# A change to a kernel

A Trainium2 kernel in raw Bass. Each change is traced through the code before it is run; then its result is given, and at the end why.

## The inputs

From the reference program:

~~~python
kernel_name = 'mk_macaron_d1_jaxref_r8_ff24c4'
~~~

The reference program's inputs, by name, type and shape:

~~~text
L0_attn_hidden_states: float32 [1, 2048, 256]
L0_attn_in_proj_w: float32 [256, 1344]
L0_attn_conv_w: float32 [768, 4]
L0_attn_conv_b: float32 [768]
L0_attn_A_log: float32 [64]
L0_attn_D: float32 [64]
L0_attn_dt_bias: float32 [64]
L0_attn_norm_w: float32 [512]
L0_attn_out_proj_w: float32 [512, 256]
L0_ffn_lut: float32 [16]
L0_ffn_gate_idx: int32 [688, 256]
L0_ffn_up_idx: int32 [688, 256]
L0_ffn_down_idx: int32 [256, 688]
~~~

## The kernel

This version passes the check below. Parts that the changes do not touch are left out, as marked.

~~~python
import math
from contextlib import ExitStack
import concourse.bass as bass
from concourse import mybir
F32 = mybir.dt.float32
F32R = mybir.dt.float32r
BF16 = mybir.dt.bfloat16
I32 = mybir.dt.int32
ALU = mybir.AluOpType
ACT = mybir.ActivationFunctionType
P = 128
L = 2048
HID = 256
KC = HID // P
TILES = L // P
GT = 4
GROUPS = TILES // GT
GN = GT * P
FF = 688
FCH = 6
FLAST = FF - 5 * P
LUT = 16
INTER = 512
HEADS = 64
PD = INTER // HEADS
NS = 128
KCONV = 4
CONV = INTER + 2 * NS
PROJ = 2 * INTER + 2 * NS + HEADS
PCH = 11
XCH = CONV // P
Q = 32
NB = P // Q
PARTS = 3
# ... lines 35 to 38 left out
HG = 16
# ... lines 40 to 45 left out
def split_mm(pe, out, w_hi, w_lo, x_hi, x_lo, start, stop):
    pe.matmul(out, w_hi, x_hi, start=start, stop=False)
    pe.matmul(out, w_hi, x_lo, start=False, stop=False)
    return pe.matmul(out, w_lo, x_hi, start=False, stop=stop)
def build_masks(pool, T, built):
    m_seg, m_end, m_row, tri, below = T["m_seg"], T["m_end"], T["m_row"], T["tri"], T["below"]
    pool.memset(m_end[:, :, :], 1.0).then_inc(built, 1)
    pool.memset(m_row[:, :, :, :], 1.0).then_inc(built, 1)
    pool.memset(tri[:, :], 1.0).then_inc(built, 1)
    pool.wait_ge(built, 3)
    n = 3
    for b in range(NB):
        r = slice(Q * b, Q * b + Q)
        pool.affine_select(out=tri[r, :], in_=tri[r, :], compare_op=ALU.is_ge, fill=0.0, base=0, pattern=[[1, Q]],
                           channel_multiplier=-1).then_inc(built, 1)
        pool.wait_ge(built, n + 1)
        n += 1
    K = PARTS * Q
    pool.tensor_scalar(below[:, :], tri[:, :], -1.0, 1.0, ALU.mult, ALU.add).then_inc(built, 1)
    pool.wait_ge(built, n + 1)
    pool.tensor_tensor(m_seg[:, :, :], tri[0:K, :].unsqueeze(2).broadcast_to([K, Q, Q]),
                       below[0:K, :].unsqueeze(1).broadcast_to([K, Q, Q]), ALU.mult).then_inc(built, 1)
    n += 2
    ends = m_end[:, 0:NB, :]
    pool.affine_select(out=ends, in_=ends, compare_op=ALU.is_gt, fill=0.0, base=0, pattern=[[0, NB], [-1, P]],
                       channel_multiplier=1).then_inc(built, 1)
    pool.wait_ge(built, n + 1)
    pool.affine_select(out=ends, in_=ends, compare_op=ALU.is_gt, fill=0.0, base=Q, pattern=[[Q, NB], [0, P]],
                       channel_multiplier=-1).then_inc(built, 1)
    pool.wait_ge(built, n + 2)
    rows = m_row[:, :, :, :]
    pool.affine_select(out=rows, in_=rows, compare_op=ALU.is_ge, fill=0.0, base=0, pattern=[[0, 2], [Q, NB], [1, Q]],
                       channel_multiplier=-1).then_inc(built, 1)
    pool.wait_ge(built, n + 3)
    block_rows = m_row[:, 0, :, :]
    pool.affine_select(out=block_rows, in_=block_rows, compare_op=ALU.is_ge, fill=0.0, base=0,
                       pattern=[[-Q, NB], [0, Q]], channel_multiplier=1).then_inc(built, 1)
# ... lines 83 to 89 left out
def build_front(nc, T, A, norm):
    with ExitStack() as ctx:
        sb = lambda n, s, d=F32: ctx.enter_context(nc.sbuf_tensor(n, s, d))
        ps = lambda n, s: ctx.enter_context(nc.psum_tensor(n, s, F32))
        sem = lambda n: ctx.enter_context(nc.semaphore(n))
# ... lines 95 to 112 left out
        bank = ((gate[0][:, :], gate[1][:, :], up[0][:, :]), (up[1][:, :], flat(down[0]), flat(down[1])))
        vec_in, x0_in, x_in, win_in, wout_in, *gu_in = map(sem, (
            "vec_in", "x0_in", "x_in", "win_in", "wout_in", "gu_in0", "gu_in1", "gu_in2", "gu_in3"))
        dn_in, ident_ok, half_ok, entry_ok, zeroed, hz, two_ok, lut_ok, table_ok = map(sem, (
            "dn_in", "ident_ok", "half_ok", "entry_ok", "zeroed", "hz", "two_ok", "lut_ok", "table_ok"))
        mask_ok, amask_ok, used_ok, aused_ok, evac_ok, split_hi, wout_s = map(sem, (
            "mask_ok", "amask_ok", "used_ok", "aused_ok", "evac_ok", "split_hi", "wout_s"))
        gate_ok, up_ok, silu_ok, h_ok, h_hi, h_lo, down_ok, res_ok, stored = map(sem, (
            "gate_ok", "up_ok", "silu_ok", "h_ok", "h_hi", "h_lo", "down_ok", "res_ok", "stored"))
        win, wout, wgu, wd, x_res = T["win"], T["wout"], T["wgu"], T["wd"], T["x_res"]
# ... lines 123 to 135 left out
        def _(sp):
# ... lines 137 to 139 left out
            sp.dma_start(T["x_res"][:, 0:GT, :], x_in_dram[:, 0:GT, :]).then_inc(x0_in, 16)
# ... lines 141 to 143 left out
            sp.dma_start(T["x_res"][:, GT:, :], x_in_dram[:, GT:, :]).then_inc(x_in, 16)
# ... lines 145 to 196 left out
        def _(dve):
# ... lines 198 to 240 left out
            for g in range(GROUPS):
# ... lines 242 to 266 left out
                for j in range(GT // 2):
                    dve.wait_ge(down_ok, g * (GT // 2) + j + 1)
                    xt = x_res[:, g * GT + 2 * j:g * GT + 2 * j + 2, :].rearrange("p t c -> p (t c)")
                    dve.scalar_tensor_tensor(xt, flat(down[j]), 0.5, xt, ALU.mult, ALU.add).then_inc(res_ok, 1)
        @block.scalar
        def _(act):
# ... lines 273 to 287 left out
            def evac(unit):
                act.wait_ge(aused_ok, unit + 1)
                for hl in range(2):
                    half = slice(H64 * hl, H64 * hl + H64)
                    if unit < QTR:
                        r = slice(H64 * (unit % 2), H64 * (unit % 2) + H64)
                        for b, cols in columns(unit):
                            ins = act.activation(wgu[r, hl, unit // 2, :, :].rearrange("p c n -> p (c n)")[:, cols],
                                                 b[half, 0:cols.stop - cols.start], ACT.Copy)
                    else:
                        d = unit - QTR
                        for e in range(2 if d < FCH - 1 else 2 - hl):
                            at = HID * e if d < FCH - 1 else 0
                            ins = act.activation(wd[H64 * e:H64 * e + H64, hl, d, :], down_bank(d)[half, at:at + HID], ACT.Copy)
                ins.then_inc(evac_ok, 1)
# ... lines 303 to 318 left out
            for g in range(GROUPS):
                for c in range(FCH):
                    r = rows(c)
                    act.wait_ge(gate_ok, g * FCH + c + 1)
                    act.activation(sg[c % 2][0:r, :], gate[c % 2][0:r, :], ACT.Silu).then_inc(silu_ok, 1)
# ... lines 324 to 326 left out
                    act.activation(hT[0:r, 0, c, :], h[0:r, :], ACT.Copy).then_inc(h_hi, 1)
# ... lines 328 to 337 left out
                    if g == 2 and c == 4:
                        act.wait_ge(wout_s, 4)
                        act.activation(wout[:, 0, :, :], wout_raw[:, :, :], ACT.Copy).then_inc(split_hi, 1)
                norm.act_hi(act, g + 1)
        @block.tensor
        def _(pe):
            x_hi, x_lo = norm.xT[:, 0], norm.xT[:, 1]
            def lookup(unit, first=0, last=PAIRS):
# ... lines 346 to 356 left out
                for p in (*range(1, PAIRS), 0)[first:last]:
# ... lines 358 to 364 left out
                    for b, cols in columns(unit):
                        ins = pe.matmul(b[:, 0:cols.stop - cols.start], table[:, p, :, :].rearrange("p a c -> p (a c)"),
                                        mask[:, cols], start=p == 1, stop=p == 0)
                    ins.then_inc(used_ok if p else aused_ok, 1)
# ... lines 369 to 375 left out
            for g in range(GROUPS):
                for c in range(FCH):
# ... lines 378 to 382 left out
                    for dst, wc, done in parts:
                        for kc in range(KC):
                            if wc == 0:
                                norm.pe_ready(pe, g, kc)
                            last = split_mm(pe, dst[:, :], wgu[:, 0, kc, wc, :], wgu[:, 1, kc, wc, :],
                                            x_hi[:, kc, norm.tokens(g)], x_lo[:, kc, norm.tokens(g)],
                                            kc == 0, kc == KC - 1)
                            if kc == KC - 1:
                                last.then_inc(done, 1)
# ... lines 392 to 403 left out
                for n, (j, t, chunks) in enumerate(parts):
                    if n < GT // 2 and g:
                        pe.wait_ge(res_ok, (g - 1) * (GT // 2) + j + 1)
                    tok = slice(P * (2 * j + t), P * (2 * j + t) + P)
                    for c in chunks:
                        if n == 0 or n == 2:
                            pe.wait_ge(h_lo, g * FCH + c + 1)
                        last = down_mm(pe, down[j][:, t, :], hT, wd, c, tok)
                    if t:
                        last.then_inc(down_ok, 1)
class Norm:
    def __init__(self, nc, ctx, T, tag, side="left", sems=None, banks=True):
        sb = lambda n, s, d=F32: ctx.enter_context(nc.sbuf_tensor(tag + n, s, d, side=side))
        sem = lambda n: (sems or ctx).enter_context(nc.semaphore(tag + n))
        self.T = T
# ... lines 419 to 425 left out
        self.pt = [ctx.enter_context(nc.psum_tensor(f"{tag}pt{k}", [P, GN], F32)) for k in range(KC)] if banks else None
        self.stat_ok, self.mv_ok, self.ve_ok, self.rstd_ok = map(sem, ("stat_ok", "mv_ok", "ve_ok", "rstd_ok"))
        self.xn_ok, self.pt_ok, self.hi_ok, self.lo_ok = map(sem, ("xn_ok", "pt_ok", "hi_ok", "lo_ok"))
        self.stat_seen = sem("stat_seen")
# ... lines 430 to 436 left out
    def dve_stats(self, dve, g):
        for t in range(GT):
            dve.bn_stats(self.stats[:, t, :], self.rows(g, t)).then_inc(self.stat_ok, 1)
        dve.wait_ge(self.stat_ok, (g + self.base) * GT + GT)
# ... lines 441 to 443 left out
        dve.wait_ge(self.mv_ok, (g + self.base) * GT + GT)
# ... lines 445 to 456 left out
    def pe_transpose(self, pe, g):
        pe.wait_ge(self.xn_ok, (g + self.base) * GT + GT)
        pe.wait_ge(self.lo_ok, (g + self.base) * KC + KC)
        for kc in range(KC):
            for t in range(GT):
                last = pe.transpose(self.pt[kc][:, P * t:P * t + P], self.xn[:, t, P * kc:P * kc + P],
                                    self.T["ident"][:, :])
        last.then_inc(self.pt_ok, 1)
    def act_hi(self, act, g):
        act.wait_ge(self.pt_ok, g + self.base + 2)
        for kc in range(KC):
            act.activation(self.xT[:, 0, kc, self.tokens(g)], self.pt[kc][:, :], ACT.Copy).then_inc(self.hi_ok, 1)
    def dve_lo(self, dve, g):
        for kc in range(KC):
            dve.wait_ge(self.hi_ok, (g + self.base) * KC + kc + 1)
# ... lines 472 to 475 left out
def build_in_proj(nc, T, norm):
    with ExitStack() as ctx:
        sb = lambda n, s, d=F32: ctx.enter_context(nc.sbuf_tensor(n, s, d))
        sem = lambda n: ctx.enter_context(nc.semaphore(n))
        norm.base = GROUPS
        HALO = KCONV - 1
        H = GN // 2
        HT = H // P
# ... lines 484 to 492 stand in the diff
        rest, rest_t = ln, ln.rearrange("p (t h) -> p t h", h=HEADS)
        raw = T["w"][:, 0:2, :].rearrange("p a t -> p (a t)")
        e = T["w"][:, 2:4, :].rearrange("p a t -> p (a t)")
# ... lines 496 to 502 stand in the diff
        def quarter(src, q):
            bank_q = src[q // 2][:, q % 2 * HT * P:q % 2 * HT * P + HT * P].rearrange("p (t c) -> p t c", t=HT)
            return bank_q.rearrange("p t (k h) -> p k t h", k=2)
# ... lines 506 to 517 stand in the diff
        @block.vector
        def _(dve):
            dve.tensor_scalar(cw[:, :, :], cw[:, :, :], MUP_X, None, ALU.mult).then_inc(w_ok, 1)
            dve.memset(pre[:, :, 0:HALO], 0.0).then_inc(carry_ok, XCH)
# ... lines 522 to 524 left out
            for g in range(GROUPS):
# ... lines 526 to 528 left out
                for n, x in enumerate(CONVS):
                    if not ahead and n == 0:
                        dve.wait_ge(eA_ok, 1)
                        dve.tensor_scalar(A_col[:, :], A_col[:, :], -1.0, None, ALU.mult).then_inc(A_ok, 1)
# ... lines 533 to 542 left out
                    if not ahead and n == 3:
                        dve.wait_ge(hi_ok, GROUPS)
                        for q in range(GROUPS):
                            dve.tensor_tensor(by_token(rest_t, q), quarter(norm.pt, q), by_token(ab[:, 0, :, :], q),
                                              ALU.subtract).then_inc(rest_ok, 1)
                    if not ahead and n == 4:
                        dve.wait_ge(hi_ok, GROUPS + 1)
                        dve.wait_ge(rest_ok, GROUPS)
                        dve.tensor_tensor(rest[:, :], rest[:, :], part(1), ALU.subtract).then_inc(rest_ok, 1)
                    dve.wait_ge(ev_ok, AT[g, 4 + x] + 1)
# ... lines 553 to 562 left out
        def _(pool):
            norm.pool_rstd(pool, LAST)
            for g in range(LAST):
                if g == 0:
                    pool.memset(T["xbd"][:, :, :, :], 0.0).then_inc(T["blank"], 1)
                for n, x in enumerate(CONVS):
                    pool.wait_ge(tap_ok, (g * XCH + n + 1) * HALO)
                    pool.tensor_copy(pre[:, x, 0:HALO], pre[:, x, GN:GN + HALO]).then_inc(carry_ok, 1)
            pool.wait_ge(tr_dt, 2)
            pool.memset(T["w"][:, :, :], 0.0).then_inc(T["blank"], 1)
        @block.scalar
        def _(act):
            act.wait_ge(w_ok, 1)
            def silu(g, n):
                act.wait_ge(tap_ok, (g * XCH + n + 1) * HALO)
                dst = conv_out(g, CONVS[n])
                act.activation(dst, dst, ACT.Silu).then_inc(silu_ok, 1)
            def evac(g, c):
                n = AT[g, c]
                act.wait_ge(mm_ok, n + 1)
                src = bank[n % 4][:, :]
                if c < 4:
                    act.activation(zs[:, g, c, :], src, ACT.Silu, scale=MUP_Z).then_inc(ev_ok, 1)
                elif c < 4 + XCH:
                    x = c - 4
                    act.wait_ge(carry_ok, g * XCH + CONVS.index(x) + 1 if g else XCH)
                    act.activation(pre[:, x, HALO:HALO + GN], src, ACT.Copy)
                    act.activation(conv_out(g, x), src.rearrange("p (t c) -> p t c", c=P), ACT.Identity,
                                   scale=cw[:, x, HALO:HALO + 1], bias=cb[:, x:x + 1]).then_inc(ev_ok, 1)
                else:
                    for k, r in halves:
                        act.activation(raw[r, H * g:H * g + H], src[r, H * k:H * k + H], ACT.Identity,
                                       bias=T["dt_b"][r, 0:1]).then_inc(raw_ok, 1)
                    act.wait_ge(raw_ok, 2 * g + 2)
# ... lines 597 to 646 stand in the diff
                sp.wait_ge(hi_ok, part + GROUPS)
                for b in range(NB):
                    sp.dma_start(T["abk"][Q * part:Q * part + Q, b, :, :], ab[Q * b:Q * b + Q, part, :, :]
                                 ).then_inc(T["abk_in"], 16)
        @block.tensor
        def _(pe):
            x_hi, x_lo = norm.xT[:, 0], norm.xT[:, 1]
            for n, (g, c) in enumerate(ORDER):
                if n >= 4:
                    pe.wait_ge(ev_ok, n - 3)
                for kc in range(KC):
                    if (g, c) in ((g, CONV_C[0]), (LAST, DT)):
                        norm.pe_ready(pe, g, kc)
                    ins = split_mm(pe, bank[n % 4][:, :], win[:, 0, kc, c, :], win[:, 1, kc, c, :],
                                   x_hi[:, kc, norm.tokens(g)], x_lo[:, kc, norm.tokens(g)], kc == 0, kc == KC - 1)
# ... lines 662 to 668 stand in the diff
                                           T["ident"][:, :])
                    ins.then_inc(tr_dt, 1)
                    pe.wait_ge(by_head, 1)
                    pe.wait_ge(norm.lo_ok, 2 * GROUPS * KC + KC)
                    for t in range(GROUPS * HT):
# ... lines 674 to 679 stand in the diff
        ps = lambda n, s: ctx.enter_context(nc.psum_tensor(n, s, F32))
        sem = lambda n: ctx.enter_context(nc.semaphore(n))
# ... lines 682 to 690 stand in the diff
        bg = [sb(f"bg_{b}", [P, 2 * P + Q]) for b in range(2)]
        gs = [sb(f"gs_{b}", [P, Q]) for b in range(2)]
        tmp, y, yf, sq, u = (sb(n, [P, INTER]) for n in ("tmp", "y", "yf", "sq", "u"))
        ssum = sb("ssum", [P, 2, P])
# ... lines 695 to 706 stand in the diff
            "gate_ok", "up_ok", "silu_ok", "h_ok", "h_hi", "h_lo", "down_ok", "sum_ok"))
        hT, h, sg, wgu, wd = T["f2_hT"], T["f2_h"], (T["f2_sg0"], T["f2_sg1"]), T["wgu"], T["wd"]
        norm.pt = [t[:, :, :].rearrange("p a c -> p (a c)") for t in seg]
        gate, up = (BG[:, :], XB[:, :]), (new[:, :], prior[:, :])
        down = (intra[:, :, :, :].rearrange("p b h d -> p (b h d)"), yo[:, :])
        LAST = TILES - 1
# ... lines 713 to 719 stand in the diff
                eng.wait_ge(s[name], value)
        def steps():
            for c in range(TILES + 2):
                yield c, c - 1, c - 2, c < TILES, 0 <= c - 1 < TILES, c >= 2
        def heads(ap):
            return ap.rearrange("p (h d) -> p h d", d=PD)
# ... lines 726 to 728 left out
        def _(sp):
            sp.wait_ge(s["yf_ok"], 4 * 12)
            sp.wait_ge(s["from_ok"], 12)
            for name in ("wgu", "wd"):
                chip = T[name][tuple([slice(None)] * len(T[name].shape))].bitcast(F32)
# ... lines 734 to 736 left out
            for g in range(GROUPS):
                sp.wait_ge(sum_ok, (g + 1) * (GT // 2))
                sp.dma_start(dst[:, g * GT:g * GT + GT, :], x_res[:, g * GT:g * GT + GT, :]).then_inc(stored, 16)
            sp.wait_ge(stored, 16 * GROUPS)
        @block.tensor
        def _(pe):
            def segments(a, n):
# ... lines 744 to 748 left out
                if n == 0:
                    for i in range(NB + 1):
                        for part in range(PARTS):
                            ins = pe.matmul(out[:, i, :], T["m_end"][:, i, :], ab[:, part, a, :], start=part == 0,
                                            stop=part == PARTS - 1)
                else:
                    for i in range(IU):
                        for b in range(NB):
                            ins = pe.matmul(out[Q * b:Q * b + Q, i, :], T["m_seg"][:, IU * (n - 1) + i, :],
# ... lines 758 to 763 stand in the diff
                elif c:
                    wait(pe, "t2_ok", TILES)
                    wait(pe, "y1_ok", TILES)
                else:
                    pe.wait_ge(loaded, 32)
                    wait(pe, "bgs_ok", TILES)
                    wait(pe, "state_ok", TILES)
                parts = [(gate[c % 2], c, gate_ok), (up[c % 2], 5 + c, up_ok)] if c < FCH - 1 \
                    else [(gate[c % 2], GUC - 1, gate_ok)]
                for bank, wc, done in parts:
                    for kc in range(KC):
                        if wc == 0:
                            norm.pe_ready(pe, g, kc)
                        last = split_mm(pe, bank, wgu[:, 0, kc, wc, :], wgu[:, 1, kc, wc, :],
                                        x_hi[:, kc, norm.tokens(g)], x_lo[:, kc, norm.tokens(g)], kc == 0, kc == KC - 1)
                    last.then_inc(done, 1)
            def product(g):
# ... lines 781 to 783 left out
                if g == 0:
                    pe.wait_ge(hz, 1)
                    wait(pe, "y_ok", TILES)
                    wait(pe, "res_ok", TILES)
                for n, (j, t, chunks) in enumerate(parts):
                    if n < GT // 2 and g:
                        pe.wait_ge(sum_ok, (g - 1) * (GT // 2) + j + 1)
                    tok = slice(P * (2 * j + t), P * (2 * j + t) + P)
                    for c in chunks:
                        if n == 0 or n == 2:
                            pe.wait_ge(h_lo, g * FCH + c + 1)
                        last = down_mm(pe, down[j][:, HID * t:HID * t + HID], hT, wd, c, tok)
# ... lines 796 to 806 stand in the diff
                    wait(pe, "bgs_ok", a)
                    pe.transpose(BG[:, 0:P], cv[:, a, 4, :], T["ident"][:, :])
                    pe.matmul(BG[:, P:2 * P], cv[:, a, 4, :], cv[:, a, 5, :], start=True, stop=True)
                    for b in range(NB):
                        r = slice(Q * b, Q * b + Q)
                        ins = pe.matmul(BG[r, 2 * P:2 * P + Q], cv[:, a, 4, r], cv[:, a, 5, r], start=True, stop=True)
                    ins.then_inc(s["bg_ok"], 1)
                    segments(a, 0)
                if do_z:
                    if z == LAST:
                        hidden(0, 1)
                    wait(pe, "y_ok", z + 1)
                    wait(pe, "res_ok", z)
                    for b in range(NB):
                        ins = pe.transpose(yo[:, P * b:P * b + P], y[:, P * b:P * b + P], T["ident"][:, :])
                    ins.then_inc(s["ytr_ok"], 1)
                    if z == LAST:
# ... lines 824 to 841 stand in the diff
                    wait(pe, "state_ok", b_ + 1)
                    for b in range(NB):
                        for g in range(4):
                            ins = pe.matmul(XB[Q * g:Q * g + Q, P * b:P * b + P], cv[:, b_, 5, Q * b:Q * b + Q],
                                            state[b_ % 2][:, P * g:P * g + P], start=True, stop=True)
                    ins.then_inc(s["from_ok"], 1)
                    wait(pe, "w_ok", NB * (b_ + 1) if b_ < LAST else NB * LAST + NB - 1)
                    wait(pe, "y1_ok", b_)
                    for b in range(1, NB):
                        for g in range(4):
                            ins = pe.matmul(prior[Q * g:Q * g + Q, P * b:P * b + P],
                                            bg[b_ % 2][:, P + Q * b:P + Q * b + Q], w[:, b - 1, P * g:P * g + P],
                                            start=True, stop=True)
                    ins.then_inc(s["prior_ok"], 1)
                    if b_ < LAST:
                        pe.matmul(new[:, :], bg[b_ % 2][:, 0:P], w[:, NB - 1, :], start=True, stop=True
                                  ).then_inc(s["new_ok"], 1)
                    else:
                        wait(pe, "m_ok", (UNITS - 1) * TILES)
# ... lines 861 to 888 stand in the diff
                for c in range(0 if g else 4, FCH):
                    hidden(g, c)
                if g < GROUPS - 1:
                    norm.pe_transpose(pe, g + 1)
                product(g)
        @block.scalar
        def _(act):
            def decays(a, n):
# ... lines 897 to 900 left out
                else:
                    wait(act, "w_ok", NB * (a - 1))
                    wait(act, "tmp_ok", a - 1)
                    act.activation(ends[a % 2][:, :].rearrange("p (n h) -> p n h", h=HEADS), seg[u_ % 2][:, 0:NB + 1, :],
                                   ACT.Exp).then_inc(s["exp_ok"], 1)
            def silu(g, c):
                act.wait_ge(gate_ok, g * FCH + c + 1)
                act.activation(sg[c % 2][0:rows(c), :], gate[c % 2][0:rows(c), :], ACT.Silu).then_inc(silu_ok, 1)
# ... lines 909 to 923 stand in the diff
                    wait(act, "new_ok", a - 1)
                    act.activation(bg[a % 2][:, :], BG[:, 0:2 * P + Q], ACT.Copy).then_inc(s["bgs_ok"], 1)
                    decays(a, 0)
                    decays(a, 1)
# ... lines 928 to 934 stand in the diff
                    silu(0, 1)
                if do_z:
                    wait(act, "yf_ok", 4 * (z + 1))
                    wait(act, "red_ok", z)
                    act.activation(sq[:, :], yf[:, :], ACT.Square).then_inc(s["sq_ok"], 1)
                    wait(act, "u_ok", z + 1)
                    wait(act, "out_ok", z)
                    act.activation(uh[:, 0, :, :], u[:, :].rearrange("p (g t) -> p g t", g=4), ACT.Copy
# ... lines 943 to 950 stand in the diff
                    for c in range(2, 4):
                        silu(0, c)
                        high(0, c)
                if do_a:
                    decays(a, 3)
                if do_z:
                    wait(act, "out_ok", z + 1)
                    wait(act, "rs_ok", z)
                    act.activation(ve[:, :], yo[:, HID:HID + 1], ACT.Identity, scale=1.0 / INTER,
                                   bias=eps[:, 0:1]).then_inc(s["ve_ok"], 1)
                if do_a:
                    decays(a, 4)
                if b_ == LAST:
                    silu(0, 0)
                    high(0, 0)
            for g in range(GROUPS):
                for c in range(0 if g else 4, FCH):
                    silu(g, c)
# ... lines 969 to 972 left out
        def _(dve):
# ... lines 974 to 994 left out
            for a, b_, z, do_a, do_b, do_z in steps():
                if do_a:
                    wait(dve, "x_ok", a + 1)
                    wait(dve, "xbd_ok", NB * (a - 1))
                    wait(dve, "w_ok", NB * (a - 1))
                    dve.tensor_tensor(heads(xdt[a % 2][:, :]), heads(XB[:, :]),
                                      T["dt_tok"][:, a, :].unsqueeze(2).broadcast_to([P, HEADS, PD]), ALU.mult
                                      ).then_inc(s["xdt_ok"], 1)
                if do_z:
# ... lines 1004 to 1006 left out
                    for g in range(4):
# ... lines 1008 to 1011 left out
                        ).then_inc(s["yf_ok"], 1)
                    wait(dve, "yf_ok", 4 * (z + 1))
                    wait(dve, "uhi_ok", z)
                    wait(dve, "ulo_ok", z)
                    dve.tensor_tensor(u[:, :].rearrange("p (g t) -> p g t", g=4),
                                      yf[:, :].rearrange("p (g t) -> p g t", g=4),
                                      zs[:, z // GT, :, z % GT * P:z % GT * P + P], ALU.mult).then_inc(s["u_ok"], 1)
                    wait(dve, "sq_ok", z + 1)
                    wait(dve, "out_ok", z)
# ... lines 1021 to 1023 left out
                    dve.tensor_tensor(ssum[:, 0, :], ssum[:, 0, :], ssum[:, 1, :], ALU.add).then_inc(s["red_ok"], 1)
# ... lines 1025 to 1035 left out
                if do_a:
                    wait(dve, "gs_ok", a + 1)
                    wait(dve, "intra_ok", a - 1)
                    masked(a, 1)
                    masked(a, 2)
                if do_b:
                    wait(dve, "dl_ok", 4)
# ... lines 1043 to 1052 left out
                if do_b:
                    wait(dve, "t1_ok", b_ + 1)
                    dve.tensor_tensor(y[:, P:], prior[:, P:], y[:, P:], ALU.add).then_inc(s["y1_ok"], 1)
                if do_b and b_ < LAST:
# ... lines 1057 to 1059 left out
                    dve.tensor_tensor(state[(b_ + 1) % 2][:, :], new[:, :], tmp[:, :], ALU.add).then_inc(s["state_ok"], 1)
                if do_a:
                    masked(a, 3)
                if do_z:
                    wait(dve, "out_ok", z + 1)
                    wait(dve, "rs_ok", z + 1)
                    dve.scalar_tensor_tensor(x_res[:, z, :], yo[:, 0:HID], rstd[:, 0:1], x_res[:, z, :], ALU.mult,
                                             ALU.add).then_inc(s["res_ok"], 1)
                if do_b:
                    wait(dve, "intra_ok", b_ + 1)
# ... lines 1070 to 1083 left out
            for g in range(GROUPS):
# ... lines 1085 to 1094 left out
                for j in range(GT // 2):
                    dve.wait_ge(down_ok, g * (GT // 2) + j + 1)
                    xt = x_res[:, g * GT + 2 * j:g * GT + 2 * j + 2, :].rearrange("p t c -> p (t c)")
                    dve.scalar_tensor_tensor(xt, down[j], 0.5, xt, ALU.mult, ALU.add).then_inc(sum_ok, 1)
        @block.gpsimd
        def _(pool):
            def weighted(a, n):
                wait(pool, "exp_ok", a * UNITS + 1)
                wait(pool, "xdt_ok", a + 1)
                wait(pool, "prior_ok" if n < NB - 1 else "new_ok", a)
                r = slice(0, Q * (n + 1))
                pool.tensor_tensor(heads(w[r, n, :]), heads(xdt[a % 2][r, :]),
# ... lines 1107 to 1113 stand in the diff
                    wait(pool, "bgs_ok", a + 1)
                    wait(pool, "m_ok", (UNITS - 1) * (a - 1))
                    pool.tensor_tensor(gs[a % 2][:, :], bg[a % 2][:, 2 * P:], T["tri"][:, :], ALU.mult
                                       ).then_inc(s["gs_ok"], 1)
                if do_b and b_ < LAST:
                    wait(pool, "exp_ok", b_ * UNITS + 1)
                    wait(pool, "state_ok", b_ + 1)
                    pool.tensor_tensor(heads(tmp[:, :]), heads(state[b_ % 2][:, :]),
                                       ends[b_ % 2][:, NB * HEADS:].unsqueeze(2).broadcast_to([P, HEADS, PD]), ALU.mult
                                       ).then_inc(s["tmp_ok"], 1)
                if do_z:
                    wait(pool, "uhi_ok", z + 1)
                    wait(pool, "out_ok", z)
                    pool.tensor_tensor(uh[:, 1, :, :].rearrange("p g t -> p (g t)"), u[:, :],
                                       uh[:, 0, :, :].bitcast(F32).rearrange("p g t -> p (g t)"), ALU.subtract
                                       ).then_inc(s["ulo_ok"], 1)
                if do_a:
# ... lines 1131 to 1134 left out
                if do_z:
                    wait(pool, "ve_ok", z + 1)
                    wait(pool, "res_ok", z)
# ... lines 1138 to 1144 left out
                if b_ == LAST:
                    wait(pool, "seg_ok", UNITS * TILES)
                    wait(pool, "xdt_ok", TILES)
# ... lines 1148 to 1150 left out
def build(nc, A, out):
    T = {}
    for name, shape, dt in (("wgu_dram", (P, 2, KC, GUC, P), F32), ("wd_dram", (P, 2, FCH, HID), F32)):
        T[name] = nc.dram_tensor(name, shape, dt, kind="Internal").ap()
    with ExitStack() as base:
# ... lines 1156 to 1158 left out
        put(base, ("x_res", [P, TILES, HID]), ("wout", [P, 2, 4, HID], F32R), ("ident", [P, P]), ("ones", [P, 1]),
            ("m_half", [P, GT]), ("m_seg", [PARTS * Q, Q, Q], BF16), ("m_end", [P, NB + 1, P], BF16),
            ("m_row", [P, 2, NB, Q], BF16), ("tri", [P, Q]), ("below", [P, Q]), ("vec", [P, sum(n for _, n in VEC)]))
        T["built"] = base.enter_context(nc.semaphore("built"))
# ... lines 1163 to 1166 left out
        ffn_w = (("wgu", [P, 2, KC, GUC, P], F32R), ("wd", [P, 2, FCH, HID], F32R))
        mamba_t = (("cv", [P, TILES, XCH, P]), ("zs", [P, GROUPS, 4, GN]), ("dl", [P, 2, NB, TILES, HG]),
                   ("xbd", [P, HEADS, NB, PD]), ("w", [P, NB, INTER]), ("dt_tok", [P, TILES, HEADS]),
                   ("ab", [P, PARTS, TILES, HEADS], BF16), ("abk", [PARTS * Q, NB, TILES, HEADS], BF16))
        with ExitStack() as plan:
# ... lines 1172 to 1175 left out
            put(plan, ("f2_h", [P, GN]))
            put(plan, ("plan_zs", [P, words(*[t[1] for t in mamba_t[1:5]]) - NORM_WORDS - GN]))
            put(plan, ("f2_hT", [P, 2, FCH, GN], F32R), ("f2_sg0", [P, GN]), ("f2_sg1", [P, GN]))
        with ExitStack() as win_s:
            norm = Norm(nc, win_s, T, "n1_", side="right")
            put(win_s, ("win", [P, 2, KC, PCH, P], F32R), side="right")
            with ExitStack() as ffn1:
                put(ffn1, *ffn_w)
                build_front(nc, T, A, norm)
# ... lines 1185 to 1190 stand in the diff
def _laid_out(inputs):
    import numpy as np
    get = lambda name: np.asarray(inputs[name])
    gate, up, down = (get(f"L0_ffn_{n}_idx") for n in ("gate", "up", "down"))
    cut = 5 * P
    gu = np.full((HID, GUC * P), LUT, gate.dtype)
    gu[:, 0:cut], gu[:, cut:2 * cut] = gate.T[:, 0:cut], up.T[:, 0:cut]
    gu[:, 2 * cut:2 * cut + FLAST], gu[:, 2 * cut + H64:2 * cut + H64 + FLAST] = gate.T[:, cut:], up.T[:, cut:]
    dn = np.full((HALVES * H64, HID), LUT, down.dtype)
# ... lines 1200 to 1203 left out
    rows = {"lut_pair": np.concatenate([np.tile(lut[0:PAIRS], (H64, 1)),
# ... lines 1205 to 1208 left out
            "d_ch": np.repeat(get("L0_attn_D").reshape(4, HG).T, PD, axis=0)}
    return dict(x=get("L0_attn_hidden_states"), in_w=np.concatenate([w, w[:, PROJ - HEADS:]], axis=1),
                out_w=get("L0_attn_out_proj_w"), gu=gu.reshape(QTR, H64, GUC * P).swapaxes(0, 1),
                dn=dn.reshape(HALVES, H64, HID).swapaxes(0, 1), vec=np.concatenate([rows[n] for n, _ in VEC], axis=1))
# ... lines 1213 to 1225 left out
~~~

## The check

Each version is built for the chip and then run in the instruction-level simulator with its race detector on. The run must end, and the outputs must be finite and agree with the reference within bounds. A version can fail by a data race, a semaphore race, a deadlock, NaN or inf, wrong values, a read of memory that it has not written, or a refusal by the build. The simulator fills memory that was never written with NaN and refuses most reads of bytes that still belong to an earlier tile. The race detector takes semaphore waits and drains, with what follows from them, as order. Queue order serves between TensorE's matmuls and transposes, except in the row-tile case below; on another engine it does not order a compute instruction's write after an earlier compute instruction's read, whatever the distance. It also counts as data races, when nothing orders them, two engines on one PSUM bank and 32-partition quadrant, reads included; two matmuls from different row tiles of one tiling mode into one bank and quadrant; and two Pool instructions in which different Q7 cores both read or both write the same 16 partitions, the cores being counted from each operand's start partition. A wait on an engine's compute instruction covers its earlier compute instructions. Most reads of SBUF or PSUM bytes last written under another tensor's name are refused, padding included.

## Change 1, to the kernel above

~~~diff
--- before.py
+++ after.py
@@ -484,9 +484,10 @@
         ALL = GROUPS * H
         LAST = GROUPS - 1
         pre = sb("pre", [P, XCH, HALO + GN])
-        A_col, spare = sb("A_col", [P, 1]), sb("spare", [P, 1])
-        bank = [ctx.enter_context(nc.psum_tensor(f"pj{b}", [P, GN], F32)) for b in range(4)]
-        pt_dt = [ctx.enter_context(nc.psum_tensor(f"pt_dt{k}", [P, GN], F32)) for k in range(2)]
+        A_col = sb("A_col", [P, 1])
+        kept = [T[n][:, :] for n in ("new", "prior", "intra", "yo")]
+        bank = [ctx.enter_context(nc.psum_tensor(f"pj{b}", [P, GN], F32))[:, :] for b in range(2)] + kept[0:2]
+        pt_dt = kept[2:]
         win, cv, zs, dt_tok, ab, dl = (T[n] for n in ("win", "cv", "zs", "dt_tok", "ab", "dl"))
         cw, cb = T["conv_w"], T["conv_b"]
         u, ln = (dl[:, n, :, :, :].rearrange("p b t h -> p (b t h)") for n in range(2))
@@ -496,7 +497,9 @@
         mm_ok, ev_ok, carry_ok, tap_ok, silu_ok, w_ok = map(sem, ("mm_ok", "ev_ok", "carry_ok", "tap_ok", "silu_ok", "w_ok"))
         raw_ok, abs_ok, exp_ok, eA_ok, A_ok, u_ok, nd_ok, ln_ok, s_ok, dt_ok = map(sem, (
             "raw_ok", "abs_ok", "exp_ok", "eA_ok", "A_ok", "u_ok", "nd_ok", "ln_ok", "s_ok", "dt_ok"))
-        tr_dt, dttok_ok, by_head, hi_ok, rest_ok = map(sem, ("tr_dt", "dttok_ok", "by_head", "part_ok", "rest_ok"))
+        tr_dt, dttok_ok, by_head, hi_ok, rest_ok, row_ok = map(sem, (
+            "tr_dt", "dttok_ok", "by_head", "part_ok", "rest_ok", "row_ok"))
+        MASKS = 3 + NB + 2 + 4
         part = lambda n: ab[:, n, :, :].rearrange("p t h -> p (t h)")
         by_token = lambda t, q: t[:, q * GT:q * GT + GT, :].rearrange("p (k t) h -> p k t h", k=2)
         halves = [(k, slice(HEADS * k, HEADS * k + HEADS)) for k in range(2)]
@@ -506,12 +509,11 @@
         CONVS = (4, 5, 0, 1, 2, 3)
         DT = 10
         CONV_C = tuple(4 + x for x in CONVS)
-        ORDER = [(g, c) for g in range(LAST) for c in (CONV_C[0], DT, *CONV_C[1:], *((DT + 1,) if g == LAST - 1 else ()),
-                                                        0, 1, 2, 3)]
-        ORDER = [(LAST, DT) if c > DT else (g, c) for g, c in ORDER]
-        ORDER += [(LAST, c) for c in (*CONV_C[0:4], 0, CONV_C[4], 1, CONV_C[5], 2, 3)]
+        ORDER = [(g, c) for g in range(LAST) for c in (*CONV_C[0:2], DT, *CONV_C[2:], *((0, 1, 2, 3) if g < LAST - 1 else ()))]
+        ORDER += [(LAST, DT), *((LAST, c) for c in CONV_C[0:3]), (LAST - 1, 0), (LAST - 1, 1), (LAST, CONV_C[3]),
+                  (LAST - 1, 2), (LAST - 1, 3), (LAST, CONV_C[4]), (LAST, CONV_C[5]), *((LAST, c) for c in range(4))]
         AT = {chunk: n for n, chunk in enumerate(ORDER)}
-        TRANSPOSE_BEHIND = CONV_C[3]
+        TRANSPOSE_BEHIND = CONV_C[1]
         block = ctx.enter_context(nc.Block())
         def conv_out(g, x):
             return cv[:, g * GT:g * GT + GT, x, :]
@@ -597,50 +599,50 @@
                     act.sem_inc(ev_ok, 1)
             for g, c in ORDER:
                 evac(g, c)
-                if c == DT and 0 < g < LAST:
+                if g < LAST - 1:
+                    if c == DT and g:
+                        silu(g - 1, XCH - 1)
+                    if c < 4:
+                        silu(g, c + 1)
+                if g == LAST - 1 and c == DT:
                     silu(g - 1, XCH - 1)
-                if g < LAST and c == CONV_C[4]:
+                if g < LAST and c == CONV_C[2]:
                     norm.act_hi(act, g + 1)
                 if g < LAST and c == CONV_C[5]:
                     silu(g, 0)
-                if g < LAST and c < 4 and (g, c) != (LAST - 1, 3):
-                    silu(g, c + 1)
                 if (g, c) == (LAST, DT):
                     act.activation(e, raw, ACT.Abs).then_inc(abs_ok, 1)
-                if (g, c) == (LAST - 1, 3):
-                    act.activation(spare[:, :], T["ones"][:, :], ACT.Ln).then_inc(abs_ok, 1)
-                    act.wait_ge(abs_ok, 2)
+                    act.wait_ge(abs_ok, 1)
                     act.activation(e, e, ACT.Exp, scale=-1.0).then_inc(exp_ok, 1)
                     act.activation(A_col[:, :], T["a_col"], ACT.Exp).then_inc(eA_ok, 1)
-                if g < LAST:
-                    continue
-                if c == CONV_C[1]:
+                if (g, c) == (LAST, CONV_C[2]):
                     act.wait_ge(u_ok, 1)
                     act.activation(ln[:, :], u[:, :], ACT.Ln).then_inc(ln_ok, 1)
-                    silu(LAST - 1, 4)
-                    silu(LAST - 1, 5)
-                if c == CONV_C[2]:
+                    silu(LAST - 1, 1)
+                if (g, c) == (LAST - 1, 0):
+                    silu(LAST - 1, 2)
+                if (g, c) == (LAST - 1, 1):
                     act.wait_ge(A_ok, 1)
                     act.wait_ge(dt_ok, 1)
                     act.activation(e, raw, ACT.Copy, scale=A_col[:, 0:1]).then_inc(by_head, 1)
-                if c == 0:
+                if (g, c) == (LAST, CONV_C[3]):
+                    silu(LAST - 1, 3)
+                if (g, c) == (LAST - 1, 2):
                     act.wait_ge(tr_dt, 2)
                     for q in range(GROUPS):
                         act.activation(by_token(ab[:, 0, :, :], q), quarter(norm.pt, q), ACT.Copy).then_inc(hi_ok, 1)
-                if c == 1:
-                    silu(LAST, 0)
+                    silu(LAST - 1, 4)
+                if (g, c) == (LAST, CONV_C[4]):
                     act.wait_ge(rest_ok, GROUPS)
                     act.activation(part(1), rest[:, :], ACT.Copy).then_inc(hi_ok, 1)
-                if c == 2:
-                    silu(LAST, 1)
-                    silu(LAST, 2)
+                if (g, c) == (LAST, CONV_C[5]):
+                    silu(LAST - 1, 5)
                     act.wait_ge(rest_ok, GROUPS + 1)
                     act.activation(part(2), rest[:, :], ACT.Copy).then_inc(hi_ok, 1)
-                if c == 3:
                     for q in range(GROUPS):
                         act.activation(by_token(dt_tok, q), quarter(pt_dt, q), ACT.Copy).then_inc(dttok_ok, 1)
-            for n in range(3, XCH):
-                silu(LAST, n)
+                if g == LAST and 1 <= c < 4:
+                    silu(LAST, c - 1)
         @block.sync
         def _(sp):
             for part in range(PARTS):
@@ -662,7 +664,7 @@
                 ins.then_inc(mm_ok, 1)
                 if g < LAST and c == TRANSPOSE_BEHIND:
                     norm.pe_transpose(pe, g + 1)
-                if g == LAST and c == 0:
+                if (g, c) == (LAST - 1, 1):
                     pe.wait_ge(dt_ok, 1)
                     for t in range(GROUPS * HT):
                         ins = pe.transpose(pt_dt[t // GT][:, t % GT * P:t % GT * P + P], raw[:, P * t:P * t + P],
@@ -674,6 +676,20 @@
                         ins = pe.transpose(norm.pt[t // GT][:, t % GT * P:t % GT * P + P], e[:, P * t:P * t + P],
                                            T["ident"][:, :])
                     ins.then_inc(tr_dt, 1)
+            pe.wait_ge(T["built"], MASKS)
+            pe.wait_ge(hi_ok, GROUPS + 2)
+            pe.wait_ge(dttok_ok, GROUPS)
+            for n in (2, 3, 0, 1):
+                if n < 2:
+                    pe.wait_ge(ev_ok, len(ORDER))
+                for half in range(2):
+                    for g in range(4):
+                        for part in range(PARTS):
+                            ins = pe.matmul(kept[n][Q * g:Q * g + Q, 256 * half:256 * half + 256],
+                                            T["m_row"][:, n // 2, n % 2 * 2 + half, :],
+                                            ab[:, part, :, HG * g:HG * g + HG], start=part == 0, stop=part == PARTS - 1)
+            ins.then_inc(row_ok, 1)
+            pe.wait_ge(row_ok, 1)
 def build_scan(nc, T, norm, out):
     with ExitStack() as ctx:
         sb = lambda n, s, d=F32: ctx.enter_context(nc.sbuf_tensor(n, s, d))
@@ -682,9 +698,11 @@
         UNITS = 5
         IU = Q // (UNITS - 1)
         EW = (NB + 1) * HEADS
-        room = sb("room", [P, 2 * FCH * GN + 2 * GN - TILES * HEADS - PARTS * TILES * HEADS // 2 - NB * TILES * HEADS // 2])
+        xbd = (sb("xbd_even", [P, HEADS, NB, PD]), T["xbd"])
+        room = sb("room", [P, 2 * FCH * GN + 2 * GN - TILES * HEADS - PARTS * TILES * HEADS // 2
+                           - NB * TILES * HEADS // 2 - HEADS * NB * PD])
         mmat = [sb(f"mmat_{b}", [P, Q, HEADS]) for b in range(2)]
-        xbd, w = T["xbd"], T["w"]
+        w = T["w"]
         ends = [sb(f"ends_{b}", [P, EW]) for b in range(2)]
         xdt = [sb(f"xdt_{b}", [P, INTER]) for b in range(2)]
         state = [sb(f"state_{b}", [P, INTER]) for b in range(2)]
@@ -695,12 +713,13 @@
         ve, eps, rstd = sb("ve_y", [P, 1]), sb("eps", [P, 1]), sb("rstd_y", [P, 1])
         uh = sb("uh", [P, 2, 4, P], F32R)
         seg = [ps(f"seg{b}", [P, IU, HEADS]) for b in range(2)]
-        XB, BG, new, prior = ps("XB", [P, INTER]), ps("BG", [P, GN]), ps("new", [P, INTER]), ps("prior", [P, INTER])
-        intra, yo = ps("intra", [P, NB, HG, PD]), ps("yo", [P, INTER])
+        XB, BG = ps("XB", [P, INTER]), ps("BG", [P, GN])
+        new, prior, yo = T["new"], T["prior"], T["yo"]
+        intra = T["intra"][:, :].rearrange("p (b h d) -> p b h d", b=NB, d=PD)
         names = ("set_ok", "x_ok", "bg_ok", "seg_ok", "exp_ok", "m_ok", "bgs_ok", "gs_ok", "xdt_ok", "w_ok", "tmp_ok",
                  "state_ok", "from_ok", "prior_ok", "new_ok", "intra_ok", "t2_ok", "t1_ok", "y1_ok", "y_ok", "ytr_ok",
                  "yf_ok", "sq_ok", "u_ok", "uhi_ok", "ulo_ok", "half_ok", "red_ok", "out_ok", "ve_ok", "rs_ok",
-                 "res_ok", "xbd_ok", "row_ok", "dl_ok")
+                 "res_ok", "xbd_ok", "late_ok", "dl_ok")
         s = {n: sem("c_" + n) for n in names}
         loaded, stored, hz = sem("ffn_loaded"), sem("stored"), sem("f2_hz")
         gate_ok, up_ok, silu_ok, h_ok, h_hi, h_lo, down_ok, sum_ok = (sem("f2_" + n) for n in (
@@ -713,7 +732,6 @@
         cv, zs, x_res, wout, ab, dl = (T[n] for n in ("cv", "zs", "x_res", "wout", "ab", "dl"))
         row_bank = [t.rearrange("p (b t) -> p b t", b=2) for t in (
             new[:, :], prior[:, :], intra[:, :, :, :].rearrange("p b h d -> p (b h d)"), yo[:, :])]
-        MASKS = 3 + NB + 2 + 4
         block = ctx.enter_context(nc.Block())
         def wait(eng, name, value):
             if value > 0:
@@ -758,6 +776,13 @@
                                             T["abk"][:, b, a, :], start=True, stop=True)
                 ins.then_inc(s["seg_ok"], 1)
             x_hi, x_lo = norm.xT[:, 0], norm.xT[:, 1]
+            def block_products(b_, first, last):
+                for hh in range(first, last):
+                    for g in range(4):
+                        h = HG * g + hh
+                        ins = pe.matmul(intra[Q * g:Q * g + Q, :, hh, :], mmat[b_ % 2][:, :, h], xbd[b_ % 2][:, h, :, :],
+                                        start=True, stop=True)
+                return ins
             def hidden(g, c):
                 if g or c >= 2:
                     pe.wait_ge(h_ok, g * FCH + c - 1)
@@ -796,11 +821,11 @@
                     if t:
                         last.then_inc(down_ok, 1)
             pe.wait_ge(T["blank"], 2)
-            pe.wait_ge(T["built"], MASKS)
-            pe.wait_ge(T["abk_in"], 16 * PARTS * NB)
             for a, b_, z, do_a, do_b, do_z in steps():
                 if do_a:
                     wait(pe, "t2_ok", a - 1)
+                    if a == TILES - GT:
+                        wait(pe, "late_ok", 3)
                     for g in range(4):
                         ins = pe.transpose(XB[:, P * g:P * g + P], cv[:, a, g, :], T["ident"][:, :])
                     ins.then_inc(s["x_ok"], 1)
@@ -824,18 +849,10 @@
                         hidden(0, 2)
                         hidden(0, 3)
                 if do_a:
+                    if a == 0:
+                        pe.wait_ge(T["abk_in"], 16 * PARTS * NB)
                     segments(a, 1)
                     segments(a, 2)
-                if a == 0:
-                    for n in range(4):
-                        for half in range(2):
-                            for g in range(4):
-                                for part in range(PARTS):
-                                    ins = pe.matmul(row_bank[n][Q * g:Q * g + Q, half, :],
-                                                    T["m_row"][:, n // 2, n % 2 * 2 + half, :],
-                                                    ab[:, part, :, HG * g:HG * g + HG], start=part == 0,
-                                                    stop=part == PARTS - 1)
-                        ins.then_inc(s["row_ok"], 1)
                 if do_b:
                     wait(pe, "dl_ok", 4)
                     wait(pe, "xdt_ok", min(a, TILES - 1) + 1)
@@ -861,28 +878,27 @@
                         norm.pe_transpose(pe, 0)
                 if do_a:
                     segments(a, 3)
-                if do_z:
-                    wait(pe, "yf_ok", 4 * (z + 1))
-                    wait(pe, "red_ok", z + 1)
-                    pe.matmul(yo[:, HID:HID + 1], ssum[:, 0, :], T["ones"][:, 0:1], start=True, stop=True)
-                    wait(pe, "uhi_ok", z + 1)
-                    wait(pe, "ulo_ok", z + 1)
-                    for k in range(4):
-                        ins = split_mm(pe, yo[:, 0:HID], uh[:, 0, k, :], uh[:, 1, k, :], wout[:, 0, k, :],
-                                       wout[:, 1, k, :], k == 0, k == 3)
-                    ins.then_inc(s["out_ok"], 1)
-                if b_ == LAST:
-                    hidden(0, 0)
                 if do_b:
                     wait(pe, "m_ok", (UNITS - 1) * (b_ + 1))
                     wait(pe, "xbd_ok", NB * (b_ + 1))
                     wait(pe, "y_ok", b_)
-                    for hh in range(HG):
-                        for g in range(4):
-                            h = HG * g + hh
-                            ins = pe.matmul(intra[Q * g:Q * g + Q, :, hh, :], mmat[b_ % 2][:, :, h], xbd[:, h, :, :],
-                                            start=True, stop=True)
-                    ins.then_inc(s["intra_ok"], 1)
+                    block_products(b_, 0, HG // 2)
+                if do_z:
+                    wait(pe, "yf_ok", 4 * (z + 1))
+                    wait(pe, "uhi_ok", z + 1)
+                    for k in range(4):
+                        for hl in range(2):
+                            pe.matmul(yo[:, 0:HID], uh[:, 0, k, :], wout[:, hl, k, :], start=k + hl == 0, stop=False)
+                    wait(pe, "ulo_ok", z + 1)
+                    for k in range(4):
+                        pe.matmul(yo[:, 0:HID], uh[:, 1, k, :], wout[:, 0, k, :], start=False, stop=k == 3)
+                    wait(pe, "red_ok", z + 1)
+                    pe.matmul(yo[:, HID:HID + 1], ssum[:, 0, :], T["ones"][:, 0:1], start=True, stop=True
+                              ).then_inc(s["out_ok"], 1)
+                if b_ == LAST:
+                    hidden(0, 0)
+                if do_b:
+                    block_products(b_, HG // 2, HG).then_inc(s["intra_ok"], 1)
                 if do_a:
                     segments(a, 4)
             for g in range(GROUPS):
@@ -909,15 +925,12 @@
             def high(g, c):
                 act.wait_ge(h_ok, g * FCH + c + 1)
                 act.activation(hT[0:rows(c), 0, c, :], h[0:rows(c), :], ACT.Copy).then_inc(h_hi, 1)
-            def blocks_of_x(b_, first, last):
-                wait(act, "xdt_ok", b_ + 1)
-                wait(act, "intra_ok", b_)
-                for b in range(first, last):
-                    r = slice(Q * b, Q * b + Q)
-                    act.activation(xbd[r, :, b, :], heads(xdt[b_ % 2][r, :]), ACT.Copy).then_inc(s["xbd_ok"], 1)
+            act.wait_ge(T["blank"], 2)
+            wait(act, "set_ok", 2)
+            for x in range(1, 4):
+                last = cv[:, TILES - GT:, x, :]
+                act.activation(last, last, ACT.Silu).then_inc(s["late_ok"], 1)
             for a, b_, z, do_a, do_b, do_z in steps():
-                if do_b:
-                    blocks_of_x(b_, 0, 1)
                 if do_a:
                     wait(act, "bg_ok", a + 1)
                     wait(act, "gs_ok", a - 1)
@@ -928,7 +941,6 @@
                     decays(a, 2)
                 if a == 0:
                     for n in range(4):
-                        wait(act, "row_ok", n + 1)
                         act.activation(dl[:, n // 2, n % 2 * 2:n % 2 * 2 + 2, :, :].rearrange("p b t h -> p b (t h)"),
                                        row_bank[n], ACT.Exp).then_inc(s["dl_ok"], 1)
                 if z == LAST:
@@ -943,8 +955,12 @@
                                    ).then_inc(s["uhi_ok"], 1)
                 if b_ == LAST:
                     norm.act_hi(act, 0)
-                if do_b:
-                    blocks_of_x(b_, 1, NB)
+                if do_a:
+                    wait(act, "xdt_ok", a + 1)
+                    wait(act, "intra_ok", a - 1)
+                    for b in range(NB):
+                        r = slice(Q * b, Q * b + Q)
+                        act.activation(xbd[a % 2][r, :, b, :], heads(xdt[a % 2][r, :]), ACT.Copy).then_inc(s["xbd_ok"], 1)
                 if z == LAST:
                     act.wait_ge(hz, 1)
                     high(0, 1)
@@ -1107,7 +1123,8 @@
                                    ends[a % 2][r, n * HEADS:(n + 1) * HEADS].unsqueeze(2)
                                    .broadcast_to([Q * (n + 1), HEADS, PD]), ALU.mult).then_inc(s["w_ok"], 1)
             pool.memset(eps[:, :], EPS).then_inc(s["set_ok"], 1)
-            pool.wait_ge(s["set_ok"], 1)
+            pool.memset(xbd[0][:, :, :, :], 0.0).then_inc(s["set_ok"], 1)
+            pool.wait_ge(s["set_ok"], 2)
             pool.wait_ge(T["blank"], 2)
             for a, b_, z, do_a, do_b, do_z in steps():
                 if do_a:
@@ -1185,6 +1202,8 @@
             mamba = ExitStack()
             put(mamba, *mamba_t)
             T["abk_in"], T["blank"] = (mamba.enter_context(nc.semaphore(n)) for n in ("abk_in", "blank"))
+            for name in ("new", "prior", "intra", "yo"):
+                T[name] = mamba.enter_context(nc.psum_tensor(name, [P, INTER], F32, side="right"))
             build_in_proj(nc, T, norm)
         build_scan(nc, T, norm2, out)
         mamba.close()
~~~

### Trace

1. Hunks in order.
- Projection: `spare` goes. `kept` = T's new, prior, intra, yo; `bank` = pj0, pj1, new, prior; `pt_dt` = intra, yo.
- New semaphore `row_ok`; MASKS moves here.
- ORDER is rewritten and TRANSPOSE_BEHIND becomes CONV_C[1].
- The ACT schedule of silu, Ln, Exp and parts is re-placed; silu(LAST, 3..5) leaves.
- The PE dt transposes now follow (LAST-1, 1).
- The row matmuls move to the end of the projection on PE.
- Scan: `xbd_even` is carved from `room`; PSUM handles come from T; `late_ok` replaces the scan's `row_ok`.
- `block_products` is split in two around a re-ordered output product.
- ACT does late silus, and fills xbd[a%2] at step a instead of step b_.
- Pool memsets xbd[0]; build allocates four right-side banks.

2. ORDER. CONV_C = (8,9,4,5,6,7). Groups 0 and 1 give 8,9,10,4,5,6,7,0,1,2,3, which is 11 each. Group 2 gives 8,9,10,4,5,6,7. The tail is (3,10),(3,8),(3,9),(3,4),(2,0),(2,1),(3,5),(2,2),(2,3),(3,6),(3,7),(3,0..3), 15 entries. The total is 22+7+15 = 44, each pair once, so `ev_ok, len(ORDER)` is 44 and AT is complete.

3. Can the tail deadlock? DVE at g=3, n=0 needs eA_ok, which ACT gives after evac(3,10). ACT then evacuates (3,8), (3,9), (3,4) and waits u_ok; the `u` lines are left out, but their inputs, e and exp_ok, are already made. By_head is after evac(2,1) and waits dt_ok, a DVE step that needs ln_ok. PE raises mm_ok for (2,1) before its own `pe.wait_ge(dt_ok, 1)`, so ACT can reach by_head. Then tr_dt reaches 2 and PE runs (3,5). ACT after (2,2) waits tr_dt 2 and gives hi_ok 4. DVE at n==3 needs hi_ok 4, which asks nothing more of DVE. After (3,6) ACT waits rest_ok 4, from n==3, and gives hi_ok 5. DVE n==4 gives rest_ok 5, and after (3,7) ACT gives 6. The chain runs forward.

4. Earlier transposes: PE after (g,9) waits xn_ok of group g+1. Where DVE makes xn inside its loop is left out. Anything before conv n=2 is safe, since ev of (g,8) and (g,9) come first. No printed line shows it later. act_hi(g+1) follows evac(g,4), after the transposes in PE order. Is xT of group 2 still intact for (2,0)..(2,3), now after group 3's chunks? The passing code already wrote group g+1 while (g,0..3) were unread, so those two token ranges differ, and no group beyond 3 is written.

5. Silus. Group 0: 0 after (0,7), 1..4 after c=0..3, 5 after (1,10). Group 1 ends at (2,10). Group 2: 0 after (2,7), then 1,2,3,4,5 after (3,4),(2,0),(3,5),(2,2),(3,7). Group 3: 0,1,2 after c=1,2,3. CONVS[3..5] are x=1,2,3, and the scan's late loop applies Silu to tiles 12..15 of exactly those. None is doubled or lost.

6. Row matmuls. Intra and yo were last read by ACT's four dt_tok copies: `pe.wait_ge(dttok_ok, GROUPS)`. All three parts of ab are in by hi_ok 6. New and prior are banks n%4 = 2,3, freed by ev_ok 44. Each (half, g) group finishes before the next `start`, so clearing bits in the same bank and quadrant harms nothing. The out slice [32,256] has the old extent. `built` counts 3+4+2+4 = 13.

7. The removed scan wait on row_ok: who orders ACT's Exp of row_bank? ACT first waits bg_ok 1, raised by a PE instruction after the row matmuls, and a wait covers earlier PE work. PE overwriting those banks still waits dl_ok 4.

8. PE in the scan no longer waits abk_in at once. Segments(0,0) reads m_end and ab, both already waited for; abk is read from segments(0,1), behind the new wait at a == 0. XB and BG take the left banks of pj0 and pj1, whose evacuations are covered by ev_ok 44. Seg takes the old norm.pt; its DVE reads are covered through rest_ok and hi_ok.

9. PSUM count: pt 2 + pj 2 left, 4 right = 8; in the scan seg 2, XB, BG + 4 = 8. Each is 512 fp32, one bank. The `side` argument is used for SBUF in passing code; for PSUM the printed lines do not show it.

10. `xbd_even` is 64·4·8 = 2048 words; room falls from 2560 to 512, so addresses after it stay. By plan, f2_hT starts at dt_tok: 1024+1536+2048 = 4608 words, then room. So xbd_even covers words 4608..6656, the end of hT and all of sg0. Is sg0 written too early? silu(0,0) runs at c=16 after gate_ok from hidden(0,0), behind block_products(14) of c=15 on PE; b_=15 uses T["xbd"]. hT's hi part stays below 3072 and the lo parts from c=3 come later. No clash.

11. At the start of the scan, xbd_even lies over `pre` (3090 words). Pool's memset and ACT's late Silu meet DVE's last taps, which read pre and write cv. No printed semaphore covers taps n=4 and 5 of group 3: ACT's `tap_ok` waits go only through n=2, and its `rest_ok` wait for GROUPS + 1 through n=3. The order must come from the end of the Block. DVE's last lines are left out. The earlier code ended ACT with silu(LAST,5) incrementing a semaphore of the closing context, with no later wait printed, which fits a Block end that drains each engine. It is an inference; this is the riskiest place.

12. xbd double buffering. ACT at step a waits set_ok 2, blank 2, xdt_ok a+1 and intra_ok a-1, meaning b_=a-2, same parity, is finished. At a=0,1 there is none; at a=15 intra_ok 14. PE waits xbd_ok NB·(b_+1). DVE's reuse of xdt waits xbd_ok NB·(a-1), raised at steps up to a-2. Step a-1 on PE raises intra for a-2 after out(a-3), which needs sq and uhi from ACT's step a-1, so there is no cycle.

13. Output product. PE waits yf_ok, uhi_ok, then ulo_ok, then red_ok. Eight hi products start at k+hl==0; four lo products follow; the ones column starts last, so its bit clear hits a finished sum. out_ok sits on the last matmul. The three products per k match split_mm. Pool's ulo needs out_ok z, and DVE's red needs sq_ok; neither needs this step's intra. DVE waits out_ok for res before intra_ok, matching PE order: first half, out, second half. Hidden(0,0) between halves needs act_hi(0), which ACT issues after uh.

14. Late silu: PE waits late_ok 3 at a=12, before reading cv x=0..3 of tiles 12..15. DVE reads after x_ok inherit that.

15. Weighing: counts, banks and wait chains close. What remains is the Block boundary for DVE's last taps against Pool's memset of xbd[0] and ACT's late Silu, where a race would be met first if the boundary did not drain; a smaller doubt is the unseen place of xn. For a pass, the riskiest new access is `pool.memset(xbd[0][:, :, :, :], 0.0)`, closed by the end of `nc.Block()`; for later readers `wait(act, "set_ok", 2)` closes it. The forecast is a pass.

Verdict before the run: it passes the check (chance of passing: 75 in 100).

### Result

The version passed the check. It also gave the right result on a Trainium2 chip.

## Why change 1 passed

A near version read memory that it had not written, or went out of bounds:

~~~text
RuntimeError: Attempt to read data for psum tensor new (id: 19) accessed memory that's potentially conflicting with
  - pj2 (line 488, 
~~~

From that version to this one:

~~~diff
--- before.py
+++ after.py
@@ -486,6 +486,7 @@
         pre = sb("pre", [P, XCH, HALO + GN])
         A_col = sb("A_col", [P, 1])
-        bank = [ctx.enter_context(nc.psum_tensor(f"pj{b}", [P, GN], F32)) for b in range(4)]
-        pt_dt = [ctx.enter_context(nc.psum_tensor(f"pt_dt{k}", [P, GN], F32)) for k in range(2)]
+        kept = [T[n][:, :] for n in ("new", "prior", "intra", "yo")]
+        bank = [ctx.enter_context(nc.psum_tensor(f"pj{b}", [P, GN], F32))[:, :] for b in range(2)] + kept[0:2]
+        pt_dt = kept[2:]
         win, cv, zs, dt_tok, ab, dl = (T[n] for n in ("win", "cv", "zs", "dt_tok", "ab", "dl"))
         cw, cb = T["conv_w"], T["conv_b"]
@@ -685,5 +686,5 @@
                     for g in range(4):
                         for part in range(PARTS):
-                            ins = pe.matmul((*bank[2:], *pt_dt)[n][Q * g:Q * g + Q, 256 * half:256 * half + 256],
+                            ins = pe.matmul(kept[n][Q * g:Q * g + Q, 256 * half:256 * half + 256],
                                             T["m_row"][:, n // 2, n % 2 * 2 + half, :],
                                             ab[:, part, :, HG * g:HG * g + HG], start=part == 0, stop=part == PARTS - 1)
@@ -713,6 +714,7 @@
         uh = sb("uh", [P, 2, 4, P], F32R)
         seg = [ps(f"seg{b}", [P, IU, HEADS]) for b in range(2)]
-        XB, BG, new, prior = ps("XB", [P, INTER]), ps("BG", [P, GN]), ps("new", [P, INTER]), ps("prior", [P, INTER])
-        intra, yo = ps("intra", [P, NB, HG, PD]), ps("yo", [P, INTER])
+        XB, BG = ps("XB", [P, INTER]), ps("BG", [P, GN])
+        new, prior, yo = T["new"], T["prior"], T["yo"]
+        intra = T["intra"][:, :].rearrange("p (b h d) -> p b h d", b=NB, d=PD)
         names = ("set_ok", "x_ok", "bg_ok", "seg_ok", "exp_ok", "m_ok", "bgs_ok", "gs_ok", "xdt_ok", "w_ok", "tmp_ok",
                  "state_ok", "from_ok", "prior_ok", "new_ok", "intra_ok", "t2_ok", "t1_ok", "y1_ok", "y_ok", "ytr_ok",
@@ -1201,4 +1203,6 @@
             put(mamba, *mamba_t)
             T["abk_in"], T["blank"] = (mamba.enter_context(nc.semaphore(n)) for n in ("abk_in", "blank"))
+            for name in ("new", "prior", "intra", "yo"):
+                T[name] = mamba.enter_context(nc.psum_tensor(name, [P, INTER], F32, side="right"))
             build_in_proj(nc, T, norm)
         build_scan(nc, T, norm2, out)
~~~

The easiest break is the handover of row sums. The row matmuls now end the projection, while `row_bank[n]` is read by ACT's `ACT.Exp` in `build_scan`. The check refuses most reads of bytes last written under another tensor's name, ACT's Exp here included, so address and order are not enough.

The line that keeps it right is `T[name] = mamba.enter_context(nc.psum_tensor(name, [P, INTER], F32, side="right"))`. `mamba` stays open until after `build_scan`, so `kept` in the projection and `new, prior, yo = T["new"], T["prior"], T["yo"]` plus `intra` in the scan are the same tensors.

The near version wrote `(*bank[2:], *pt_dt)[n]`, whose entry 0 is `pj2`, then allocated a fresh `new` in the scan. Its message names that pair: reading `new` conflicts with `pj2`. Likely the reader is the Exp of `row_bank[0]`. In the kernel before the change the scan's own PE wrote `row_bank[n]` first, and ACT waited `wait(act, "row_ok", n + 1)`.

Order holds too: PE waits `hi_ok`, `dttok_ok` and `ev_ok` before the row matmuls, and ACT's `bg_ok` wait covers them before Exp.

The trace in hindsight. Recounted: 22+7+15 = 44 chunks, MASKS 13, `room` 2560 to 512 words, `xbd_even` at 4608 to 6656.

Steps 6 and 7 closed the order of the row sums. The name rule, which the near version broke, was never tested: step 1 only notes that handles come from T, and the riskiest place was put elsewhere.

Steps 4 and 11 rested on left-out DVE lines; step 11 also on an inference about the end of the Block, and step 9 left the PSUM `side` argument open. The result settles that the build accepts that argument, and that the simulator reports no race at the Block boundary or over xn.

To carry over. When a producer of PSUM data moves into an earlier allocation context than its reader, check that both use one tensor handle whose context stays open across both, as well as the waits between them.
